# Weight chunk loads of the LSTM split into column halves, with new pacing waits on the load queue and new thresholds in the consumers

A Trainium2 kernel in raw Bass, reviewed for correctness before it was run.

## The reference

~~~python
import numpy as np
import jax
import jax.numpy as jnp
def _softmax(x, axis=-1):
    return jax.nn.softmax(x, axis=axis)
def _gelu(x):
    return jax.nn.gelu(x, approximate=True)
def _silu(x):
    return jax.nn.silu(x)
def _sigmoid(x):
    return jax.nn.sigmoid(x)
def _layernorm(x, axis=-1, eps=1e-05):
    m = jnp.mean(x, axis=axis, keepdims=True)
    v = jnp.var(x, axis=axis, keepdims=True)
    return (x - m) / jnp.sqrt(v + eps)
def _scatter_add(tgt, idx, src, axis=0):
    return tgt.at[idx].add(src)
def _segment_sum(src, seg, n):
    return jax.ops.segment_sum(src, seg, n)
kernel_name = 'mk_cond_resid_d2_seqx_r2_a05498'
def setup_inputs(seed: int=0):
    np.random.seed(seed)
    _w = jnp.asarray
    def _rec_inputs():
        import jax
        import jax.numpy as jnp
        _rk = jax.random.key(seed)
        x = -0.000125 + 0.9999 * jax.random.normal(jax.random.fold_in(_rk, 1), (32, 128, 512), jnp.float32)
        _lenS = 128 - jax.random.randint(jax.random.fold_in(_rk, 7), (32,), 0, max(1, 128 // 4) + 1, jnp.int32)
        _lenS2 = 128 - jax.random.randint(jax.random.fold_in(_rk, 8), (32,), 0, max(1, 128 // 4) + 1, jnp.int32)
        cond_1024 = -0.00493535 + 1.00056 * jax.random.normal(jax.random.fold_in(_rk, 11), (32, 512), jnp.float32)
        return (x, cond_1024)
    x, cond_1024 = _rec_inputs()
    def _L0_cond_setup():
        import jax, jax.numpy as jnp
        import numpy as np
        N, T, D, H = (64, 256, 512, 512)
        key = jax.random.key(seed)
        k1, k2, k3, k4 = jax.random.split(key, 4)
        x = jax.random.normal(k1, (N, T, D), dtype=jnp.float32)
        h0 = jax.random.normal(k2, (N, H), dtype=jnp.float32)
        Wx = jax.random.normal(k3, (D, H), dtype=jnp.float32) / np.sqrt(D)
        Wh = jax.random.normal(k4, (H, H), dtype=jnp.float32) / np.sqrt(H)
        b = jnp.zeros((H,), dtype=jnp.float32)
        return {'x': x, 'h0': h0, 'Wx': Wx, 'Wh': Wh, 'b': b}
    _L0_cond_all = _L0_cond_setup()
    _L0_cond_in = {k: v for k, v in _L0_cond_all.items() if k in ('Wx', 'Wh', 'b')}
    del _L0_cond_all
    def _L1_cond_setup():
        import jax, jax.numpy as jnp
        import numpy as np
        import math
        N, T, D, H = (64, 256, 512, 512)
        key = jax.random.key(seed)
        k1, k2, k3, k4 = jax.random.split(key, 4)
        x = jax.random.normal(k1, (N, T, D), dtype=jnp.float32)
        h0 = jax.random.normal(k2, (N, H), dtype=jnp.float32)
        Wx = jax.random.normal(k3, (D, 4 * H), dtype=jnp.float32) / math.sqrt(D)
        Wh = jax.random.normal(k4, (H, 4 * H), dtype=jnp.float32) / math.sqrt(H)
        b = jnp.zeros((4 * H,), dtype=jnp.float32)
        return {'x': x, 'h0': h0, 'Wx': Wx, 'Wh': Wh, 'b': b}
    _L1_cond_all = _L1_cond_setup()
    _L1_cond_in = {k: v for k, v in _L1_cond_all.items() if k in ('Wx', 'Wh', 'b')}
    del _L1_cond_all
    return {'x': x, 'cond_1024': cond_1024, 'L0_cond_Wx': _L0_cond_in['Wx'], 'L0_cond_Wh': _L0_cond_in['Wh'], 'L0_cond_b': _L0_cond_in['b'], 'L1_cond_Wx': _L1_cond_in['Wx'], 'L1_cond_Wh': _L1_cond_in['Wh'], 'L1_cond_b': _L1_cond_in['b']}
def reference(x, cond_1024, L0_cond_Wx, L0_cond_Wh, L0_cond_b, L1_cond_Wx, L1_cond_Wh, L1_cond_b):
    import jax
    import jax.numpy as jnp
    def _L0_cond_ref(x, h0, Wx, Wh, b):
        import jax, jax.numpy as jnp
        import numpy as np
        N, T, D, H = (64, 256, 512, 512)
        xW = jnp.einsum('ntd,dh->nth', x, Wx) + b
        xW_t = jnp.swapaxes(xW, 0, 1)
        def step(prev_h, xw):
            next_h = jnp.tanh(prev_h @ Wh + xw)
            return (next_h, next_h)
        _, h_t = jax.lax.scan(step, h0, xW_t)
        return jnp.swapaxes(h_t, 0, 1)
    def _L1_cond_ref(x, h0, Wx, Wh, b):
        import jax, jax.numpy as jnp
        import numpy as np
        import math
        N, T, D, H = (64, 256, 512, 512)
        Hdim = h0.shape[1]
        xW = jnp.einsum('ntd,dg->ntg', x, Wx) + b
        def step(carry, xw_t):
            prev_h, prev_c = carry
            a = xw_t + prev_h @ Wh
            i = jax.nn.sigmoid(a[:, :Hdim])
            f = jax.nn.sigmoid(a[:, Hdim:2 * Hdim])
            o = jax.nn.sigmoid(a[:, 2 * Hdim:3 * Hdim])
            g = jnp.tanh(a[:, 3 * Hdim:])
            next_c = f * prev_c + i * g
            next_h = o * jnp.tanh(next_c)
            return ((next_h, next_c), next_h)
        c0 = jnp.zeros_like(h0)
        _, hs = jax.lax.scan(step, (h0, c0), jnp.swapaxes(xW, 0, 1))
        return jnp.swapaxes(hs, 0, 1)
    x = x + _L0_cond_ref(x, cond_1024, L0_cond_Wx, L0_cond_Wh, L0_cond_b)
    x = x + _L1_cond_ref(x, cond_1024, L1_cond_Wx, L1_cond_Wh, L1_cond_b)
    return x
_drawn_inputs = setup_inputs
def setup_inputs(seed=0):
    import zlib
    import numpy as np
    out = dict(_drawn_inputs(seed))
    spreads = {'L0_cond_b': (0.0, 0.1), 'L1_cond_b': (0.0, 0.295)}
    factors = {}
    for name, (base, spread) in spreads.items():
        noise = np.random.default_rng([zlib.crc32(name.encode()), seed]).standard_normal(out[name].shape)
        drawn = base * np.exp(spread * noise) if base else spread * noise
        out[name] = jnp.asarray(drawn.astype(out[name].dtype))
    for name, factor in factors.items():
        out[name] = (out[name] * factor).astype(out[name].dtype)
    return out
~~~

## The kernel before

This version passed the check below.

Parts that the change does not touch are left out, as marked.

~~~python
from contextlib import ExitStack
import concourse.bass as bass
from concourse import mybir
ALU = mybir.AluOpType
ACT = mybir.ActivationFunctionType
F32 = mybir.dt.float32
F16 = mybir.dt.float16
BF16 = mybir.dt.bfloat16
I32 = mybir.dt.int32
P = 128
TG = 4
DMA = 16
LAG = 7
NX = 8
N0 = 2
S1 = 8
G1 = S1 // TG
S2 = 28
G2 = S2 // TG
S3 = 120
R0 = 16
RG = R0 // TG
RS = R0 + 2
def rnn_lstm_kernel(nc, x, h0, WxR, WhR, bR, WxL, WhL, bL, out):
    B, T, D = x.shape
    H = WhR.shape[0]
    J = H // P
    G = WhL.shape[1] // H
    GH = G * H
    GU = G * P
    NG = T // TG
    assert D == H and B * J == P and TG * B == P and J == TG and GU == 512 and B == 32
    ctx = ExitStack()
    with ctx:
        def sb(name, shape, dt=F32):
            return ctx.enter_context(nc.sbuf_tensor(name, shape, dt))
        def bank(name):
            return ctx.enter_context(nc.psum_tensor(name, [P, 512], F32))
        def sem(name):
            return ctx.enter_context(nc.semaphore(name))
        whl_raw = [sb(f"whl_raw{k}", [P, GH]) for k in range(J)]
        wxl_raw = [sb(f"wxl_raw{k}", [P, GH]) for k in range(J)]
        whl = [[sb(f"whl_hi{k}", [P, GH], F16) for k in range(J)], [sb(f"whl_lo{k}", [P, GH], F16) for k in range(J)]]
        wxl = [[sb(f"wxl_hi{k}", [P, GH], F16) for k in range(J)], [sb(f"wxl_lo{k}", [P, GH], F16) for k in range(J)]]
        wr_raw = [sb("whr_raw", [P, J * H]), sb("wxr_raw", [P, J * H])]
        wr = [[sb(f"whr_{part}", [P, J * H], F16) for part in ("hi", "lo")], [sb(f"wxr_{part}", [P, J * H], F16) for part in ("hi", "lo")]]
        bias_l = sb("bias_l", [P, GU])
        bias_r_0 = sb("bias_r_and_zeros", [P, 2 * P])
        bias_r = bias_r_0[:, 0:P]
        xb = [sb(f"xb{i}", [P, TG, P]) for i in range(NX)]
        xT = [sb(f"xT{i}", [P, J, TG, B]) for i in range(2)]
        x16 = [[sb(f"xT_{part}{i}", [P, J, P], F16) for i in range(2)] for part in ("hi", "lo")]
        yT = [sb(f"yT{i}", [P, J, TG, B]) for i in range(2)]
        xr = [sb(f"xr{i}", [P, P]) for i in range(2)]
        h0n = sb("h0n", [P, P])
        h0T = sb("h0T", [P, P])
        pre_r = sb("pre_r", [P, P])
        h_r = [sb(f"h_r{i}", [P, P]) for i in range(2)]
        hT_r = sb("hT_r", [P, J, B])
        hT_r_hi = sb("hT_r_hi", [P, J, B], F16)
# ... lines 61 to 96 left out
        OF_H, OF_X = 0, 1
        X_PEAK = 8
        R_PEAK = 8 + NG
        bias_rows_l, bias_rows_r, spread_j = pre_l[0:J, :], pre_r[0:J, :], gates[0:J, 0:P]
        yT.append(whl_raw[0][:, 0:TG * P].rearrange("p (k t b) -> p k t b", k=J, t=TG))
        y16 = [[whl_raw[3][:, (2 * part + i) * 2 * P:(2 * part + i + 1) * 2 * P].bitcast(F16).rearrange("p (k m) -> p k m", k=J)
                for i in range(2)] for part in (0, 1)]
        def t_halves(home):
            return [home[:, part * H * 2:(part + 1) * H * 2].bitcast(F16).rearrange("p (k n) -> p k n", k=2) for part in (0, 1)]
        tw = {n: t_halves(home) for n, home in zip((1, 2, 3, 4), (whl_raw[0], whl_raw[1], whl_raw[2], wr_raw[OF_X]))}
        yA = [wr_raw[OF_H][:, i * 8 * P:(i + 1) * 8 * P].rearrange("p (a k q b) -> p a k q b", a=8, k=2, q=2) for i in range(2)]
        yS = [[wxl_raw[0][:, (2 * part + i) * 448:(2 * part + i + 1) * 448].bitcast(F16) for i in range(2)] for part in (0, 1)]
        peak_row, peak_largest, peak_wide = wxl_raw[2][0:1, 0:4 * P], wxl_raw[2][0:1, 4 * P:4 * P + 4], wxl_raw[3][:, 0:4]
        HALF = 2 * P
        zeros, bias_diff, u2 = [wxl_raw[1][:, i * HALF:(i + 1) * HALF] for i in range(3)]
        in_21 = [wxl_raw[1][:, (3 + i) * HALF:(4 + i) * HALF] for i in range(2)]
        in_22 = [wxl_raw[1][:, (5 + i) * HALF:(6 + i) * HALF] for i in range(2)]
        ps_l = [bank(f"ps_l{i}") for i in range(4)]
        ps_pk = bank("ps_pk")
        ps_r = [bank("ps_r0"), bank("ps_r1")]
        s_h0 = sem("h0_loaded")
        s_wr = [sem("whr_loaded"), sem("wxr_loaded")]
        s_bias_r = sem("bias_r_loaded")
        s_bias_l = sem("bias_l_loaded")
        s_whl = [sem(f"whl_loaded{k}") for k in range(J)]
        s_wxl = [sem(f"wxl_loaded{k}") for k in range(J)]
        x_in = [sem(f"x_loaded{i}") for i in range(NX)]
        c_zero = sem("c_zeroed")
# ... lines 125 to 200 left out
        END = T + LAG
        EXCHANGE_R = 0
        EXCHANGE = {OF_H: 1, OF_X: 2}
        R_SCALE_AT = 3
        SCALE_AT = {OF_H: 5, OF_X: 9}
        BATCHES = [(G1, 2)] + [(g, 4) for g in range(4, NG, 4)]
        BY_PRODUCT = 3
        BATCH_AT = [10, 12] + [TG * g - 6 for g, _ in BATCHES[2:BY_PRODUCT]] + [TG * g - 7 for g, _ in BATCHES[BY_PRODUCT:]]
        PRODUCT_AT, TRANSFER_AT = BATCH_AT[:BY_PRODUCT], BATCH_AT[BY_PRODUCT:]
        EXCHANGE_BEHIND = {BATCHES[i][0] - 4: i for i in range(BY_PRODUCT, len(BATCHES))}
        TURN_X_AT = {2: 1, 4: 2}
        TURN_X_AT.update({4 * g - 4: g for g in range(3, NG)})
        PEAK_AT = {8: [2, 3], 9: [4], 10: [5], 11: [6, 7]}
        PEAK_AT.update({4 * g - 19: [g] for g in range(8, NG)})
        W_MAX_AT = {5: (OF_X, 0)}
        W_LOW_AT = {6: [(OF_H, 0)], 7: [(OF_H, 1), (OF_H, 2)], 8: [(OF_H, 3)], 10: [(OF_X, 0)], 11: [(OF_X, 1)], 12: [(OF_X, 2)], 13: [(OF_X, 3)]}
        R_LOW_AT = {14: OF_X, 15: OF_H}
        W_BOUND_AT = {0: [(OF_H, 0)], 1: [(OF_H, 1)], 3: [(OF_H, 2)], 4: [(OF_H, 3)], 6: [(OF_X, 1)], 7: [(OF_X, 2)], 8: [(OF_X, 3)]}
        W_HIGH_AT = {5: [(OF_H, 0)], 6: [(OF_H, 1)], 7: [(OF_H, 2), (OF_H, 3)], 10: [(OF_X, 0), (OF_X, 1)], 11: [(OF_X, 2)], 12: [(OF_X, 3)]}
        R_HIGH_AT = {11: OF_X, 13: OF_H}
        FIRST_PRODUCTS = 2
        LAST_PRODUCTS = 9
        STEP_0_AT = {2: [0], 3: [1], 4: [2], 5: [3]}
        Y_SCALE_AT = {6: 0, 8: 1}
        T_ORDER = (1, 3, 2, 4)
        T_MADE_AT = {15 + i: range(3 * i, min(3 * i + 3, 32)) for i in range(11)}
        T_HIGH_AT = {18: [(1, 0)], 20: [(1, 1)], 21: [(3, 0)], 22: [(3, 1)], 24: [(2, 0)], 25: [(2, 1)], 27: [(4, 0)], 28: [(4, 1)]}
        T_LOW_AT = {19: [(1, 0)], 21: [(1, 1)], 22: [(3, 0)], 23: [(3, 1)], 25: [(2, 0)], 26: [(2, 1)], 28: [(4, 0)], 29: [(4, 1)]}
        CONST_AT = 30
        W_STEPS = 5
        X_STEPS = 4
        R_STEPS = 6
# ... lines 233 to 241 left out
        IN_PAIRS = S2 + LAG - 1
# ... lines 243 to 248 left out
        def y_splits(s):
            return s // TG - G1 + 1 if s < S2 else G2 - G1 + (s - S2) // 2 + 1
        def batch_of(g):
            return 0 if g < 4 else g // 4
        def r_parts(halves, whole):
            rows = J // 2 * H
            dst, src = [v[:, rows:2 * rows].rearrange("p (k m n) -> p k m n", k=J // 2, m=2) for v in (halves, whole)]
            return [(halves[:, 0:rows], whole[:, 0:rows])] + [(dst[:, :, 1 - m, :], src[:, :, m, :]) for m in (0, 1)]
        def y_pair(v, t):
            return v.rearrange("p (a q b) -> p a q b", q=2, b=B)[:, :, t // 2, :]
        def y_pair_f32(g, t):
            return yA[g % 2][:, 1:8, :, t // 2, :].rearrange("p a k b -> p (a k) b")
        def t_block(n, chunk):
            rows = wxl_raw[chunk if n in (1, 3) else 2 + chunk]
            return rows[:, 0:GH // 2] if n in (1, 4) else rows[:, GH // 2:GH]
        raw = [whl_raw, wxl_raw]
        split = [whl, wxl]
        def wait(eng, s, value):
            if value > 0:
                eng.wait_ge(s, value)
        def group(step):
            return step // TG, step % TG
        def sliced_dram(t, first):
            v = t.rearrange("b t (j u) -> j b t u", j=J)
            return [v[j, :, first:first + TG, :] for j in range(J)]
        def chunk_rows(w, k):
            return w.rearrange("(p k) n -> k p n", k=J)[k]
        def by_chunk(v):
            return v.rearrange("p (l k) -> p k l", k=J)
        def quarter(j):
            return slice(j * B, (j + 1) * B)
        def input_product_done(eng, s):
            if s == 0:
                eng.wait_ge(lstm_mm, 1)
            elif s > 0:
                eng.wait_ge(xl_mm, s)
        def x_loaded(eng, g):
            eng.wait_ge(x_in[g % NX], DMA * J * (g // NX + 1))
        def store_last(eng, j):
            done = stored if j < 2 else stored_by_act
            eng.dma_start(sliced_dram(out, T - TG)[j][:, TG - 1, :], xb[(NG - 1) % NX][quarter(j), TG - 1, :]).then_inc(done, DMA)
        block = ctx.enter_context(nc.Block())
        def load_x(eng, g):
            for j, src in enumerate(sliced_dram(x, g * TG)):
                eng.dma_start(xb[g % NX][quarter(j), :, :], src).then_inc(x_in[g % NX], DMA)
        @block.sync
        def _(sp):
            def load_chunk(dst, w, k, loaded, behind):
                sp.wait_ge(behind, DMA)
                sp.dma_start(dst, chunk_rows(w, k)).then_inc(loaded, DMA)
            sp.dma_start(wr_raw[OF_X][:, :], WxR.rearrange("(p k) n -> p (k n)", k=J)).then_inc(s_wr[OF_X], DMA)
            sp.dma_start(wr_raw[OF_H][:, :], WhR.rearrange("(p k) n -> p (k n)", k=J)).then_inc(s_wr[OF_H], DMA)
            load_chunk(whl_raw[0][:, :], WhL, 0, s_whl[0], s_wr[OF_X])
            load_chunk(whl_raw[1][:, :], WhL, 1, s_whl[1], s_wr[OF_X])
            load_x(sp, 1)
            load_chunk(whl_raw[2][:, :], WhL, 2, s_whl[2], s_wr[OF_H])
            load_chunk(whl_raw[3][:, :], WhL, 3, s_whl[3], s_whl[0])
            load_x(sp, 2)
            load_chunk(wxl_raw[0][:, :], WxL, 0, s_wxl[0], s_whl[1])
            load_chunk(wxl_raw[1][:, :], WxL, 1, s_wxl[1], s_whl[2])
            load_chunk(wxl_raw[2][:, :], WxL, 2, s_wxl[2], s_whl[3])
            load_chunk(wxl_raw[3][:, :], WxL, 3, s_wxl[3], s_wxl[0])
            sp.wait_ge(s_wxl[2], DMA)
            load_x(sp, 3)
            for g in range(4, NX):
                load_x(sp, g)
            def peaks_to_row(i):
                first, count = BATCHES[i]
                sp.wait_ge(x_peaked, first + count - G1)
                if i == BY_PRODUCT:
                    sp.wait_ge(t_split, 8)
                wait(sp, row_reduced, i - BY_PRODUCT)
                sp.dma_start(peak_row,
                             peaks[:, X_PEAK + first:X_PEAK + first + count]).then_inc(row_loaded, DMA)
            def peaks_to_all(i):
                n = i - BY_PRODUCT
                sp.wait_ge(row_reduced, n + 1)
                wait(sp, scale_step, X_STEPS * (i - 1) + 1 if n > 0 else 0)
                sp.dma_start(peak_wide, peak_largest.unsqueeze(1).broadcast_to([1, P, 4])).then_inc(wide_loaded, DMA)
            for g in range(NG - 1):
                if g in EXCHANGE_BEHIND:
                    peaks_to_row(EXCHANGE_BEHIND[g])
                    peaks_to_all(EXCHANGE_BEHIND[g])
                sp.wait_ge(out_done, TG * (g + 1))
                for j, dst in enumerate(sliced_dram(out, g * TG)):
                    sp.dma_start(dst, xb[g % NX][quarter(j), :, :]).then_inc(stored, DMA)
                if g + NX < NG:
                    sp.wait_ge(stored, DMA * J * (g + 1))
                    load_x(sp, g + NX)
            sp.wait_ge(out_done, T - 1)
            for j, dst in enumerate(sliced_dram(out, T - TG)):
                sp.dma_start(dst[:, 0:TG - 1, :], xb[(NG - 1) % NX][quarter(j), 0:TG - 1, :]).then_inc(stored, DMA)
            sp.wait_ge(out_done, T)
            for j in (0, 1):
                store_last(sp, j)
            sp.wait_ge(stored, DMA * (J * (NG + 1) - 2))
            sp.wait_ge(stored_by_act, 2 * DMA)
        @block.gpsimd
        def _(pool):
            nc.gpsimd.memset(ident[:, :], 0.0).then_inc(ident_zero, 1)
            pool.wait_ge(ident_zero, 1)
            nc.gpsimd.affine_select(out=ident[:, :], in_=ident[:, :], compare_op=ALU.not_equal, fill=1.0, base=0,
                                    pattern=[[-1, P]], channel_multiplier=1).then_inc(ident_done, 1)
            nc.gpsimd.memset(ones[:, :], 1.0).then_inc(ones_done, 1)
            nc.gpsimd.memset(bias_r_0[:, P:2 * P], 0.0).then_inc(bias_r_zeros, 1)
            def add_out(s):
                g, t = group(s)
                pool.wait_ge(lstm_h, s + 1)
                if N0 <= s + 1 < T:
                    pool.wait_ge(lstm_lo, s + 2 - N0)
                nc.gpsimd.tensor_tensor(xb[g % NX][:, t, :], xb[g % NX][:, t, :], h_l[s % 2][:, :], ALU.add).then_inc(out_done, 1)
            def add_y(r):
# ... lines 361 to 370 left out
            def t_piece(i):
# ... lines 372 to 375 left out
                if i % 8 == 0:
                    wait(pool, t_made, i)
                top, bottom = wxl_raw[chunk], wxl_raw[2 + chunk]
                left, right = slice(cols, cols + HALF), slice(GH // 2 + cols, GH // 2 + cols + HALF)
                dst, a, b = {1: (top[:, left], top[:, right], top[:, left]),
                             3: (top[:, right], bottom[:, right], top[:, right]),
                             2: (bottom[:, right], bottom[:, right], top[:, left]),
                             4: (bottom[:, left], bottom[:, left], bottom[:, right])}[n]
                nc.gpsimd.tensor_tensor(dst, a, b, ALU.subtract).then_inc(t_made, 1)
            def constants():
                pool.wait_ge(t_split, 4)
# ... lines 387 to 449 left out
        def _(act):
# ... lines 451 to 486 left out
                act.wait_ge(yT_done, s + 2)
                act.wait_ge(y_blocks, 4 * ((s - S2) // 2 + 1))
                group_scales(act, g)
                act.wait_ge(t_split, 8)
                wait(act, pair_mm, (s - S2) // 2 - 3)
                nc.scalar.activation(y_pair(yS[0][g % 2], t), y_pair_f32(g, t), ACT.Copy,
                                     scale=g_scale[:, OF_X, g:g + 1]).then_inc(y_high, 1)
            def t_block_high(n, chunk):
                act.wait_ge(t_made, 8 * T_ORDER.index(n) + 4 * (chunk + 1))
                act.wait_ge(y_split, 1)
                if n == 4:
                    act.wait_ge(r_split, 6)
                    act.wait_ge(x_mm, R0)
                nc.scalar.activation(tw[n][0][:, chunk, :], t_block(n, chunk), ACT.Copy,
                                     scale=w_scale[:, OF_X:OF_X + 1]).then_inc(t_high, 1)
            def zero_first(p):
                s = pair_step(p)
                act.wait_ge(const_done, 2)
                act.wait_ge(lstm_pre, 2 * (s - 2))
                nc.scalar.activation(gates_psum(s, 0), zeros, ACT.Copy).then_inc(a_zeroed, 1)
            def bias_second(p):
                s = pair_step(p)
                act.wait_ge(lstm_pre, 2 * (s - 2))
                g, _ = group(s)
                nc.scalar.activation(gates_psum(s + 1, 1), bias_l[:, HALF:GU], ACT.Copy,
                                     scale=g_inverses[:, 0, g:g + 1]).then_inc(b_biased, 1)
            def copy_m1(p):
                s = pair_step(p)
                act.wait_ge(m1_mm, p + 1)
                nc.scalar.activation(gates_psum(s, 1), gates_psum(s, 0), ACT.Copy).then_inc(m1_copied, 1)
            def copy_m7(p):
                s = pair_step(p)
                act.wait_ge(m5_mm, p + 1)
                nc.scalar.activation(gates_psum(s + 1, 0), gates_psum(s + 1, 1), ACT.Copy).then_inc(m7_copied, 1)
            def take_u2(p):
                s = pair_step(p)
                g, _ = group(s)
                act.wait_ge(m6_mm, p + 1)
                wait(act, in_21_done, p)
                nc.scalar.activation(u2, gates_psum(s, 1), ACT.Copy, scale=unscale[:, g:g + 1]).then_inc(u2_out, 1)
            def take_u4(p):
                s = pair_step(p)
                g, _ = group(s)
                act.wait_ge(m5_mm, p + 1)
                act.wait_ge(lstm_pre, 2 * (s - 2))
                nc.scalar.activation(in_22[p % 2], gates_psum(s, 1), ACT.Copy, scale=unscale[:, g:g + 1]).then_inc(u4_out, 1)
            def weight_bound(of, k):
                act.wait_ge((s_whl, s_wxl)[of][k], DMA)
                nc.scalar.activation(split[of][1][k][:, :].bitcast(BF16), raw[of][k][:, :], ACT.Abs,
                                     accum_out=peaks[:, J * of + k:J * of + k + 1]).then_inc(w_peaked[of], 1)
            def rnn_weight_bound():
                act.wait_ge(s_wr[OF_H], DMA)
                nc.scalar.activation(wr[OF_H][1][:, :].bitcast(BF16), wr_raw[OF_H][:, :], ACT.Abs,
                                     accum_out=peaks[:, R_PEAK + OF_H:R_PEAK + OF_H + 1]).then_inc(r_peaked, 1)
            def weight_high(of, k):
                act.wait_ge(w_step[of], W_STEPS)
                nc.scalar.activation(split[of][0][k][:, :], raw[of][k][:, :], ACT.Copy,
                                     scale=w_scale[:, of:of + 1]).then_inc(w_high[of], 1)
            def rnn_weight_high(of):
                act.wait_ge(r_step, R_STEPS)
                for dst, src in r_parts(wr[of][0], wr_raw[of]):
                    nc.scalar.activation(dst, src, ACT.Copy, scale=r_scale[:, of:of + 1]).then_inc(r_high[of], 1)
            def other_half_out(r):
                g, t = group(r)
                act.wait_ge(rnn_mm, r + 1)
                act.wait_ge(rnn_pre, r - 1)
                nc.scalar.activation(xr[r % 2][0:64, :], ps_r[r % 2][64:128, P:2 * P], ACT.Copy, scale=unscale_r[64:128, g:g + 1])
                nc.scalar.activation(xr[r % 2][64:128, :], ps_r[r % 2][0:64, P:2 * P], ACT.Copy,
                                     scale=unscale_r[0:64, g:g + 1]).then_inc(r16_out, 1)
            def seed_r(r):
                g, t = group(r)
                act.wait_ge(rnn_pre, r - 1)
                group_scales(act, g)
                if r == RS:
                    act.wait_ge(bias_r_zeros, 1)
                nc.scalar.activation(ps_r[r % 2][:, 0:2 * P], bias_r_0[:, :], ACT.Copy,
                                     scale=g_inverses[:, 3, g:g + 1]).then_inc(r_seeded, 1)
            def rnn_h_hi(r):
                g = (r + 1) // TG
                act.wait_ge(rnn_hT, r + 2)
                act.wait_ge(rnn_mm, r + 1)
                group_scales(act, g)
                nc.scalar.activation(hT_r_hi[:, :, :], hT_r[:, :, :], ACT.Copy, scale=g_scale_r[:, OF_H, g:g + 1]).then_inc(rnn_hi, 1)
            def gate_values(s):
                act.wait_ge(lstm_pre, 2 * s + 1)
                nc.scalar.activation(gates[:, 0:2 * P], pre_l[:, 0:2 * P], ACT.Sigmoid).then_inc(lstm_act, 1)
                act.wait_ge(lstm_pre, 2 * s + 2)
                nc.scalar.activation(gates[:, 3 * P:GU], pre_l[:, 3 * P:GU], ACT.Tanh).then_inc(lstm_act, 1)
                nc.scalar.activation(gates[:, 2 * P:3 * P], pre_l[:, 2 * P:3 * P], ACT.Sigmoid).then_inc(lstm_act, 1)
            def cell_tanh(s):
                act.wait_ge(lstm_c, s + 1)
                nc.scalar.activation(tanh_c[:, :], c[:, :], ACT.Tanh).then_inc(lstm_act, 1)
            def rnn_tanh(r):
                act.wait_ge(rnn_pre, r + 1)
                wait(act, y_done, r - 1)
# ... lines 582 to 634 left out
        def _(dve):
# ... lines 636 to 702 left out
                    nc.vector.reciprocal(m_scale[:, :], m_unscale[:, :]).then_inc(m_step, 1)
                if of == OF_X:
                    dve.wait_ge(w_step[OF_H], W_STEPS)
                    unit_and_products(0, w_inverse, w_scale, 2.0 ** -12, done, W_STEPS)
            def rnn_weight_scale():
                dve.wait_ge(peaks_all, EXCHANGE_R + 1)
                nc.vector.tensor_scalar(r_peak[:, :], ps_pk[:, P:P + 2], 2.0 ** -60, None, ALU.max).then_inc(r_step, 1)
                dve.wait_ge(r_step, 1)
                nc.vector.tensor_scalar(r_power[:, :].bitcast(I32), r_peak[:, :].bitcast(I32), 0x7F800000, None,
                                        ALU.bitwise_and).then_inc(r_step, 1)
                dve.wait_ge(r_step, 2)
                nc.vector.tensor_scalar(r_inverse[:, :], r_power[:, :], 2.0 ** -14, None, ALU.mult).then_inc(r_step, 1)
                dve.wait_ge(r_step, 3)
                nc.vector.reciprocal(r_scale[:, :], r_inverse[:, :]).then_inc(r_step, 1)
                unit_and_products(3, r_inverse, r_scale, 2.0 ** -14, r_step, 4)
            def x_power(i):
                (first, count), done = BATCHES[i], scale_step
                cols = slice(first, first + count)
                if i < BY_PRODUCT:
                    dve.wait_ge(peaks_all, exchange_x(i) + 1)
                    all_peaks = ps_pk[:, P:P + count]
                else:
                    dve.wait_ge(wide_loaded, DMA * (i - BY_PRODUCT + 1))
                    all_peaks = peak_wide
                nc.vector.tensor_scalar(g_bound[:, cols], all_peaks, 1.0, None, ALU.add).then_inc(done, 1)
                dve.wait_ge(done, X_STEPS * i + 1)
                nc.vector.tensor_scalar(g_power[:, cols].bitcast(I32), g_bound[:, cols].bitcast(I32), 0x7F800000, None,
                                        ALU.bitwise_and).then_inc(done, 1)
            def scales(i, done, step):
                first, count = BATCHES[i]
                cols, shape = slice(first, first + count), [P, 6, count]
                nc.vector.tensor_tensor(g_products[:, :, cols], g_power[:, cols].unsqueeze(1).broadcast_to(shape),
                                        factors[:, :].unsqueeze(2).broadcast_to(shape), ALU.mult).then_inc(done, 1)
                dve.wait_ge(done, step + 1)
                nc.vector.reciprocal(g_inverses[:, :, cols], g_products[:, :, cols]).then_inc(done, 1)
            def reduce_row(i):
                n = i - BY_PRODUCT
                dve.wait_ge(row_loaded, DMA * (n + 1))
                wait(dve, wide_loaded, DMA * n)
                nc.vector.tensor_reduce(peak_largest, peak_row.rearrange("o (p c) -> o c p", c=4), mybir.AxisListType.X,
                                        ALU.max).then_inc(row_reduced, 1)
            def x_scale(i):
                dve.wait_ge(w_step[OF_X], W_STEPS + 2)
                dve.wait_ge(scale_step, X_STEPS * i + 2)
                dve.wait_ge(r_step, R_STEPS)
                scales(i, scale_step, X_STEPS * i + 2)
            def weight_max(of, k):
                dve.wait_ge((s_whl, s_wxl)[of][k], DMA)
                nc.vector.tensor_reduce(peaks[:, J * of + k:J * of + k + 1], raw[of][k][:, :], mybir.AxisListType.X, ALU.max,
                                        apply_absolute_value=True).then_inc(w_peaked[of], 1)
            def rnn_weight_peak():
                dve.wait_ge(s_wr[OF_X], DMA)
                nc.vector.tensor_reduce(peaks[:, R_PEAK + OF_X:R_PEAK + OF_X + 1], wr_raw[OF_X][:, :], mybir.AxisListType.X, ALU.max,
                                        apply_absolute_value=True).then_inc(r_peaked, 1)
            def rnn_weight_low(of):
                dve.wait_ge(r_high[of], 3)
                for (dst, src), (high, _) in zip(r_parts(wr[of][1], wr_raw[of]), r_parts(wr[of][0], wr_raw[of])):
                    nc.vector.scalar_tensor_tensor(out=dst, in0=src, scalar=r_scale[:, of:of + 1],
                                                   in1=high, op0=ALU.mult, op1=ALU.subtract).then_inc(r_split, 1)
            def weight_low(of, k):
                dve.wait_ge(w_high[of], k + 1)
                nc.vector.scalar_tensor_tensor(out=split[of][1][k][:, :], in0=raw[of][k][:, :], scalar=w_scale[:, of:of + 1],
                                               in1=split[of][0][k][:, :], op0=ALU.mult, op1=ALU.subtract).then_inc(w_split[of], 1)
            def t_block_low(n, chunk):
                dve.wait_ge(t_high, 2 * T_ORDER.index(n) + chunk + 1)
                nc.vector.scalar_tensor_tensor(out=tw[n][1][:, chunk, :], in0=t_block(n, chunk), scalar=w_scale[:, OF_X:OF_X + 1],
                                               in1=tw[n][0][:, chunk, :], op0=ALU.mult, op1=ALU.subtract).then_inc(t_split, 1)
            def unscale_l(s):
                g, _ = group(s)
                return 1.0 if s < N0 else m_unscale[:, :] if s < S1 else unscale[:, g:g + 1]
            def cell(s):
                if s == 0:
                    dve.wait_ge(bias_done, 2)
                if s < S3:
                    dve.wait_ge(lstm_mm, s + 1)
                else:
                    dve.wait_ge(lstm_if_mm, s - S3 + 1)
                added = [bias_l[:, 0:HALF], bias_l[:, HALF:GU]]
                if s >= S2 and s % 2:
                    p = (s - S2) // 2
                    added = [in_21[p % 2], in_22[p % 2]]
                    dve.wait_ge(in_21_done, p + 1)
                    dve.wait_ge(u4_out, p + 1)
                for half in (0, 1):
                    if half == 1 and s >= S3:
                        dve.wait_ge(lstm_mm, s + 1)
                    nc.vector.scalar_tensor_tensor(out=pre_l[:, half * HALF:(half + 1) * HALF], in0=gates_psum(s, half),
                                                   scalar=unscale_l(s),
                                                   in1=added[half], op0=ALU.mult, op1=ALU.add).then_inc(lstm_pre, 1)
                dve.wait_ge(lstm_act, 4 * s + 1)
                if s == 0:
                    dve.wait_ge(c_zero, 1)
                wait(dve, lstm_c, s)
                nc.vector.tensor_tensor(fc[:, :], gates[:, P:2 * P], c[:, :], ALU.mult).then_inc(lstm_fc, 1)
                dve.wait_ge(lstm_act, 4 * s + 2)
# ... lines 798 to 878 left out
                    if R0 <= k < T:
                        rnn_h_lo(k - 1)
                    hidden(k - LAG)
                if k in PRODUCT_AT:
                    spread(exchange_x(BATCH_AT.index(k)), BATCHES[BATCH_AT.index(k)][1])
                if k - 1 in TRANSFER_AT:
                    reduce_row(BATCH_AT.index(k - 1))
                if k == SCALE_AT[OF_X]:
                    spread(EXCHANGE[OF_X], J)
                for of, chunk in W_LOW_AT.get(k, []):
                    weight_low(of, chunk)
                if LAG <= k < R0:
                    rnn_add(k)
                if R0 <= k < T:
                    rnn_add_r16(k)
                if k in R_LOW_AT:
                    rnn_weight_low(R_LOW_AT[k])
                if LAG <= k and k in TURN_X_AT:
                    turn_x(TURN_X_AT[k])
                for g in PEAK_AT.get(k, []):
                    peak_of_x(g)
                for n_t, chunk in T_LOW_AT.get(k, []):
                    t_block_low(n_t, chunk)
                if t == 0 and G1 <= n - 1 < G2:
                    y_lo(n - 1)
                if S2 <= k - 3 < T and k % 2:
                    y_pair_lo(k - 3)
                if t == 2 and RG <= n + 1 < NG:
                    x16_lo(n + 1)
                if LAG <= k < T:
                    rnn_turn(k)
                if k == SCALE_AT[OF_X]:
                    weight_scale(OF_X)
                if k - 1 in PRODUCT_AT:
                    x_power(BATCH_AT.index(k - 1))
                    x_scale(BATCH_AT.index(k - 1))
                if k - 2 in TRANSFER_AT:
                    x_power(BATCH_AT.index(k - 2))
                    x_scale(BATCH_AT.index(k - 2))
        @block.tensor
        def _(pe):
            def gate_slice(w, j):
                return w[:, :].rearrange("p (g j u) -> p j g u", j=J, u=P)[:, j, :, :]
            def step_0_recurrent(chunks):
                pe.wait_ge(h0_turned, 1)
                pe.wait_ge(bias_done, 1)
                for k in chunks:
                    pe.wait_ge(s_whl[k], DMA)
                    for j in range(J):
                        nc.tensor.matmul(ps_l[0][quarter(j), :], h0T[:, k * B:(k + 1) * B], gate_slice(whl_raw[k], j),
                                         start=(k == 0), stop=False)
            def step_0_input(k):
                pe.wait_ge(yT_done, 1)
                pe.wait_ge(s_wxl[k], DMA)
                for j in range(J):
                    last = nc.tensor.matmul(ps_l[0][quarter(j), :], yT[0][:, k, 0, :], gate_slice(wxl_raw[k], j),
                                            start=False, stop=(k == J - 1))
                if k == J - 1:
                    last.then_inc(lstm_mm, 1)
            def recurrent_l(s):
                if s < N0:
                    pe.wait_ge(lstm_hT, s)
                    for k in range(J):
                        for j in range(J):
                            last = nc.tensor.matmul(ps_l[s % 4][quarter(j), :], hT_l[:, k, :], gate_slice(whl_raw[k], j),
                                                    start=False, stop=(k == J - 1))
                    last.then_inc(lstm_mm, 1)
                    return
                m = s + 1 - N0
                if m == 1:
                    pe.wait_ge(w_split[OF_H], J)
                pe.wait_ge(lstm_hT_hi, m)
                for h_part, w_part in ((0, 0), (0, 1), (1, 0)):
                    if h_part == 1:
                        pe.wait_ge(lstm_hT_lo, m)
                    for k in range(J):
                        for j in range(J):
                            last = nc.tensor.matmul(ps_l[s % 4][quarter(j), :], (hT_hi, hT_lo)[h_part][:, k, :],
                                                    gate_slice(whl[w_part][k], j), start=False,
                                                    stop=(h_part == 1 and k == J - 1), skip_group_check=(s >= S2))
                last.then_inc(lstm_mm, 1)
            def recurrent_halves(s):
                m = s + 1 - N0
                def parts_of(half, *parts):
                    for h_part, w_part in parts:
                        for k in range(J):
                            for j in range(J):
                                last = nc.tensor.matmul(gates_psum(s, half)[quarter(j), :], (hT_hi, hT_lo)[h_part][:, k, :],
                                                        gate_slice(whl[w_part][k], j)[:, 2 * half:2 * half + 2, :], start=False,
                                                        stop=(h_part == 1 and k == J - 1), skip_group_check=True)
                    return last
                pe.wait_ge(lstm_hT_hi, m)
                parts_of(0, (0, 0), (0, 1))
                parts_of(1, (0, 0), (0, 1))
                pe.wait_ge(lstm_hT_lo, m)
                parts_of(0, (1, 0)).then_inc(lstm_if_mm, 1)
                parts_of(1, (1, 0)).then_inc(lstm_mm, 1)
            def product_l(s):
                g, t = group(s)
                wait(pe, lstm_pre, 2 * (s - 1))
                if s == 1:
                    pe.wait_ge(bias_done, 2)
                if s < S1:
# ... lines 982 to 985 left out
                    for k in range(J):
                        for j in range(J):
                            last = nc.tensor.matmul(ps_l[s % 4][quarter(j), :], y_turned(g)[:, k, t, :], gate_slice(wxl_raw[k], j),
                                                    start=(k == 0), stop=False)
                    last.then_inc(xl_mm, 1)
# ... lines 991 to 1002 left out
            def block_product(p, n, parts, done=None):
# ... lines 1004 to 1007 left out
                for y_part, w_part, k in parts:
                    stationary = yS[y_part][g % 2].rearrange("p (a k q b) -> p a k q b", a=7, k=2, q=2)[:, block, k, t // 2, :]
                    if n == 1:
                        weights = wxl[w_part][k][:, 0:GH // 2]
                    elif n == 2:
                        weights = wxl[w_part][2 + k][:, 0:GH // 2]
                    elif n == 3:
                        weights = wxl[w_part][2 + k][:, GH // 2:GH]
                    else:
                        weights = tw[{4: 4, 5: 1, 6: 2, 7: 3}[n]][w_part][:, k, :]
# ... lines 1018 to 1023 left out
            ALL = [(0, 0, 0), (0, 0, 1), (0, 1, 0), (0, 1, 1), (1, 0, 0), (1, 0, 1)]
# ... lines 1025 to 1050 left out
            def product_r(r):
                g, t = group(r)
                if r == 0:
                    pe.wait_ge(s_wr[OF_X], DMA)
                if t == 0:
                    pe.wait_ge(x_turned, g + 1)
# ... lines 1057 to 1062 left out
            def recurrent_r(r):
                if r == 0:
                    pe.wait_ge(s_wr[OF_H], DMA)
                pe.wait_ge(rnn_hT, r + 1)
                for k in range(J):
# ... lines 1068 to 1198 left out
_INS = ["x", "cond_1024", "L0_cond_Wx", "L0_cond_Wh", "L0_cond_b", "L1_cond_Wx", "L1_cond_Wh", "L1_cond_b"]
def kernel(**inputs):
# ... lines 1201 to 1205 left out
    for name in _INS:
        a = np.ascontiguousarray(inputs[name])
        arrays[f"in_{name}"] = a
        args.append(nc.dram_tensor(f"in_{name}", a.shape, mybir.dt.from_np(a.dtype), kind="ExternalInput").ap())
    shape = inputs["x"].shape
    out = nc.dram_tensor("out_0", shape, F32, kind="ExternalOutput").ap()
# ... lines 1212 to 1215 left out
~~~

## The change

Each LSTM weight chunk is now fetched as two column halves of 1024 floats per partition rather than one DMA of 2048. The SP queue is paced more finely: a chunk's first half goes out once the chunk two places ahead has landed, and its second half once half of the chunk just ahead has landed. This keeps the transfers flowing in order, so the chunk needed next arrives sooner without the queue being flooded. Consumers wait for both halves through `CHUNK = 2 * DMA`, and x groups 4 to 7 are held back until the last weight chunk is in.

~~~diff
--- before.py
+++ after.py
@@ -9,8 +9,9 @@
 I32 = mybir.dt.int32
 P = 128
 TG = 4
 DMA = 16
+CHUNK = 2 * DMA
 LAG = 7
 NX = 8
 N0 = 2
 S1 = 8
@@ -292,25 +293,29 @@
             for j, src in enumerate(sliced_dram(x, g * TG)):
                 eng.dma_start(xb[g % NX][quarter(j), :, :], src).then_inc(x_in[g % NX], DMA)
         @block.sync
         def _(sp):
-            def load_chunk(dst, w, k, loaded, behind):
-                sp.wait_ge(behind, DMA)
-                sp.dma_start(dst, chunk_rows(w, k)).then_inc(loaded, DMA)
+            def load_chunk(of, k, two_ahead, ahead):
+                rows, loaded = chunk_rows((WhL, WxL)[of], k), (s_whl, s_wxl)[of][k]
+                sp.wait_ge(*two_ahead)
+                sp.dma_start(raw[of][k][:, 0:GH // 2], rows[:, 0:GH // 2]).then_inc(loaded, DMA)
+                sp.wait_ge(ahead, DMA)
+                sp.dma_start(raw[of][k][:, GH // 2:GH], rows[:, GH // 2:GH]).then_inc(loaded, DMA)
             sp.dma_start(wr_raw[OF_X][:, :], WxR.rearrange("(p k) n -> p (k n)", k=J)).then_inc(s_wr[OF_X], DMA)
             sp.dma_start(wr_raw[OF_H][:, :], WhR.rearrange("(p k) n -> p (k n)", k=J)).then_inc(s_wr[OF_H], DMA)
-            load_chunk(whl_raw[0][:, :], WhL, 0, s_whl[0], s_wr[OF_X])
-            load_chunk(whl_raw[1][:, :], WhL, 1, s_whl[1], s_wr[OF_X])
+            load_chunk(OF_H, 0, (s_wr[OF_X], DMA), s_wr[OF_X])
+            load_chunk(OF_H, 1, (s_wr[OF_H], DMA), s_whl[0])
             load_x(sp, 1)
-            load_chunk(whl_raw[2][:, :], WhL, 2, s_whl[2], s_wr[OF_H])
-            load_chunk(whl_raw[3][:, :], WhL, 3, s_whl[3], s_whl[0])
+            load_chunk(OF_H, 2, (s_whl[0], CHUNK), s_whl[1])
+            load_chunk(OF_H, 3, (s_whl[1], CHUNK), s_whl[2])
             load_x(sp, 2)
-            load_chunk(wxl_raw[0][:, :], WxL, 0, s_wxl[0], s_whl[1])
-            load_chunk(wxl_raw[1][:, :], WxL, 1, s_wxl[1], s_whl[2])
-            load_chunk(wxl_raw[2][:, :], WxL, 2, s_wxl[2], s_whl[3])
-            load_chunk(wxl_raw[3][:, :], WxL, 3, s_wxl[3], s_wxl[0])
-            sp.wait_ge(s_wxl[2], DMA)
+            load_chunk(OF_X, 0, (s_whl[2], CHUNK), s_whl[3])
+            load_chunk(OF_X, 1, (s_whl[3], CHUNK), s_wxl[0])
+            load_chunk(OF_X, 2, (s_wxl[0], CHUNK), s_wxl[1])
+            load_chunk(OF_X, 3, (s_wxl[1], CHUNK), s_wxl[2])
+            sp.wait_ge(s_wxl[2], CHUNK)
             load_x(sp, 3)
+            sp.wait_ge(s_wxl[3], CHUNK)
             for g in range(4, NX):
                 load_x(sp, g)
             def peaks_to_row(i):
                 first, count = BATCHES[i]
@@ -530,9 +535,9 @@
                 act.wait_ge(m5_mm, p + 1)
                 act.wait_ge(lstm_pre, 2 * (s - 2))
                 nc.scalar.activation(in_22[p % 2], gates_psum(s, 1), ACT.Copy, scale=unscale[:, g:g + 1]).then_inc(u4_out, 1)
             def weight_bound(of, k):
-                act.wait_ge((s_whl, s_wxl)[of][k], DMA)
+                act.wait_ge((s_whl, s_wxl)[of][k], CHUNK)
                 nc.scalar.activation(split[of][1][k][:, :].bitcast(BF16), raw[of][k][:, :], ACT.Abs,
                                      accum_out=peaks[:, J * of + k:J * of + k + 1]).then_inc(w_peaked[of], 1)
             def rnn_weight_bound():
                 act.wait_ge(s_wr[OF_H], DMA)
@@ -746,9 +751,9 @@
                 dve.wait_ge(scale_step, X_STEPS * i + 2)
                 dve.wait_ge(r_step, R_STEPS)
                 scales(i, scale_step, X_STEPS * i + 2)
             def weight_max(of, k):
-                dve.wait_ge((s_whl, s_wxl)[of][k], DMA)
+                dve.wait_ge((s_whl, s_wxl)[of][k], CHUNK)
                 nc.vector.tensor_reduce(peaks[:, J * of + k:J * of + k + 1], raw[of][k][:, :], mybir.AxisListType.X, ALU.max,
                                         apply_absolute_value=True).then_inc(w_peaked[of], 1)
             def rnn_weight_peak():
                 dve.wait_ge(s_wr[OF_X], DMA)
@@ -922,15 +927,15 @@
             def step_0_recurrent(chunks):
                 pe.wait_ge(h0_turned, 1)
                 pe.wait_ge(bias_done, 1)
                 for k in chunks:
-                    pe.wait_ge(s_whl[k], DMA)
+                    pe.wait_ge(s_whl[k], CHUNK)
                     for j in range(J):
                         nc.tensor.matmul(ps_l[0][quarter(j), :], h0T[:, k * B:(k + 1) * B], gate_slice(whl_raw[k], j),
                                          start=(k == 0), stop=False)
             def step_0_input(k):
                 pe.wait_ge(yT_done, 1)
-                pe.wait_ge(s_wxl[k], DMA)
+                pe.wait_ge(s_wxl[k], CHUNK)
                 for j in range(J):
                     last = nc.tensor.matmul(ps_l[0][quarter(j), :], yT[0][:, k, 0, :], gate_slice(wxl_raw[k], j),
                                             start=False, stop=(k == J - 1))
                 if k == J - 1:
~~~

## The check

The check is the build for the chip, then a run in the instruction-level simulator with its race detector on. The run must end, and the outputs must be finite and agree with the reference within bounds. The ways it can end:

A. it passes
B. a data race: two accesses to the same memory (SBUF, PSUM or DRAM) that nothing orders, a PSUM bank conflict among them
C. a semaphore race: a wait that different increments can meet, or an increment or clear that is not ordered with a wait and can change what the wait sees
D. deadlock or hang: instructions wait on each other for ever, whether the build finds the cycle, the simulator stops, or the run times out
E. NaN or inf turns up in an output or on the way
F. wrong values: finite, but they differ from the reference by more than the check allows
G. a read of memory that was never written or still holds another tile's data, or an access out of bounds
H. the build refuses the kernel: no space, an operand or instruction that the hardware rules do not allow, or a check of the builder such as low-precision accumulation
I. the chip stops the program with an error

## The review, before the run

**Semaphore counts.** Each `s_whl[k]` and `s_wxl[k]` now receives two DMA completions of 16, so its total is 32. The shown consumers all moved to the total: `weight_bound`, `weight_max`, `step_0_recurrent` and `step_0_input` wait for `CHUNK`. A count of 32 needs both halves complete, so their order does not matter there. `weight_high`, `weight_low` and the later raw-weight matmuls follow these waits through `w_peaked`/`w_step`, or through program order on the PE. Parts of the kernel are not shown, so a stale `DMA` threshold there cannot be excluded, but none appears in the visible text.

**Pacing waits, the least trusted place.** `load_chunk` issues the first half, executes `sp.wait_ge(ahead, DMA)`, then issues the second half. Both halves do `.then_inc(loaded, DMA)` on the same semaphore. In order:
- Chunk 0: after `s_wr[OF_X] >= 16`, both halves go out to `s_whl[0]`. Its `ahead` is `s_wr[OF_X]`, which has one DMA behind it, so that wait is clean.
- Chunk 1: after `s_wr[OF_H] >= 16`, the first half goes out to `s_whl[1]`. Then comes `wait_ge(s_whl[0], 16)`. At this point both halves of chunk 0 have been issued and neither has been waited for. The semaphore can reach 32, and the wait asks for 16.
- That 16 can come from the first half, from the second half, or from a mix of partial engine completions.

The second half of chunk 0 is not ordered behind the first. The wait between them is on `s_wr[OF_X]`, which was already satisfied. Sharing the SP queue does not help. The Trainium skill, "DMA: Bandwidth & Descriptors", says that completion is not FIFO per issuing engine. It also says that two in-flight DMAs on one semaphore can fill each other's count, and asks for one semaphore per in-flight slot.

The same shape repeats for every later chunk. `s_whl[1]`, `s_whl[2]`, `s_whl[3]`, `s_wxl[0]`, `s_wxl[1]` and `s_wxl[2]` are each waited at 16 with two DMAs outstanding, which makes seven such waits in all.

No datum depends on these waits; they only throttle, so numbers would survive. A detector that asks which increments satisfy a wait still has no single answer at the first one.

The earlier version had no such wait in the visible code. Each weight semaphore had one DMA. `x_in` is waited at `DMA * J * (g // NX + 1)`, and `stored` at `DMA * J * (g + 1)`. Those are the full counts issued so far.

**Data races on the raw buffers.** The two halves write disjoint columns, `0:GH // 2` and `GH // 2:GH`, and readers wait for 32. The later aliases (`y16`, `tw`, `yS`, `peak_row`) sit behind the weight split chains, which are unchanged. Safe.

**Deadlock.** Every wait in `load_chunk` targets a DMA already issued on the same queue. `(s_wxl[1], CHUNK)` for chunk 7 and the final `s_wxl[2]` and `s_wxl[3]` waits at 32 are all reachable. Groups 4 to 7 only start later. Safe.

**Shapes and bounds.** `GH` is 2048, so each half is [128, 1024] fp32 with a contiguous 4 KiB run per partition, and source and destination match. The `[k]` view of `chunk_rows` slices columns normally. `raw`, `OF_H` and `OF_X` are defined before the block. Safe.

**Uninitialised reads, numerics, build rules.** Both halves together cover every column. The arithmetic is untouched, and there is no new tile, bank or dtype. Safe.

**Remaining doubt.** If the checker treats DMAs of one issuing queue as completing in order, the waits at 16 mean "first half landed" and the version passes.

Chances: A 0.22, B 0.03, C 0.70, D 0.01, E 0.01, F 0.01, G 0.01, H 0.01, I 0.00.

Forecast: C.

## The result

The version failed with a semaphore race.

~~~text
SemaphoreRace: SP (I-61) waits for semaphore $105 whl_loaded0 >= 16, which can be met by SP (I-55) (incremented it to 16) and also by SP (I-57) (incremented it to 32): on hardware the wait may pass after either.
~~~

## The repair

A later version passed the same check. Against the failing version:

~~~diff
--- before.py
+++ after.py
@@ -4,19 +4,18 @@
 ALU = mybir.AluOpType
 ACT = mybir.ActivationFunctionType
 F32 = mybir.dt.float32
 F16 = mybir.dt.float16
 BF16 = mybir.dt.bfloat16
 I32 = mybir.dt.int32
 P = 128
 TG = 4
 DMA = 16
-CHUNK = 2 * DMA
 LAG = 7
 NX = 8
 N0 = 2
 S1 = 8
 G1 = S1 // TG
 S2 = 28
 G2 = S2 // TG
 S3 = 120
 R0 = 16
@@ -113,20 +112,20 @@
         in_21 = [wxl_raw[1][:, (3 + i) * HALF:(4 + i) * HALF] for i in range(2)]
         in_22 = [wxl_raw[1][:, (5 + i) * HALF:(6 + i) * HALF] for i in range(2)]
         ps_l = [bank(f"ps_l{i}") for i in range(4)]
         ps_pk = bank("ps_pk")
         ps_r = [bank("ps_r0"), bank("ps_r1")]
         s_h0 = sem("h0_loaded")
         s_wr = [sem("whr_loaded"), sem("wxr_loaded")]
         s_bias_r = sem("bias_r_loaded")
         s_bias_l = sem("bias_l_loaded")
-        s_whl = [sem(f"whl_loaded{k}") for k in range(J)]
-        s_wxl = [sem(f"wxl_loaded{k}") for k in range(J)]
+        s_half = [[sem(f"{w}_half_loaded{k}") for k in range(J)] for w in ("whl", "wxl")]
+        s_rest = [[sem(f"{w}_rest_loaded{k}") for k in range(J)] for w in ("whl", "wxl")]
         x_in = [sem(f"x_loaded{i}") for i in range(NX)]
         c_zero = sem("c_zeroed")
         spread_j_done = sem("spread_j_done")
         bias_mm = sem("bias_product")
         bias_done = sem("bias_spread")
         h0_turned = sem("h0_turned")
         w_peaked = [sem("whl_peaked"), sem("wxl_peaked")]
         ident_zero = sem("ident_zeroed")
         ident_done = sem("ident_done")
@@ -277,50 +276,53 @@
         def by_chunk(v):
             return v.rearrange("p (l k) -> p k l", k=J)
         def quarter(j):
             return slice(j * B, (j + 1) * B)
         def input_product_done(eng, s):
             if s == 0:
                 eng.wait_ge(lstm_mm, 1)
             elif s > 0:
                 eng.wait_ge(xl_mm, s)
+        def chunk_loaded(eng, of, k):
+            eng.wait_ge(s_half[of][k], DMA)
+            eng.wait_ge(s_rest[of][k], DMA)
         def x_loaded(eng, g):
             eng.wait_ge(x_in[g % NX], DMA * J * (g // NX + 1))
         def store_last(eng, j):
             done = stored if j < 2 else stored_by_act
             eng.dma_start(sliced_dram(out, T - TG)[j][:, TG - 1, :], xb[(NG - 1) % NX][quarter(j), TG - 1, :]).then_inc(done, DMA)
         block = ctx.enter_context(nc.Block())
         def load_x(eng, g):
             for j, src in enumerate(sliced_dram(x, g * TG)):
                 eng.dma_start(xb[g % NX][quarter(j), :, :], src).then_inc(x_in[g % NX], DMA)
         @block.sync
         def _(sp):
             def load_chunk(of, k, two_ahead, ahead):
-                rows, loaded = chunk_rows((WhL, WxL)[of], k), (s_whl, s_wxl)[of][k]
-                sp.wait_ge(*two_ahead)
-                sp.dma_start(raw[of][k][:, 0:GH // 2], rows[:, 0:GH // 2]).then_inc(loaded, DMA)
+                rows = chunk_rows((WhL, WxL)[of], k)
+                sp.wait_ge(two_ahead, DMA)
+                sp.dma_start(raw[of][k][:, 0:GH // 2], rows[:, 0:GH // 2]).then_inc(s_half[of][k], DMA)
                 sp.wait_ge(ahead, DMA)
-                sp.dma_start(raw[of][k][:, GH // 2:GH], rows[:, GH // 2:GH]).then_inc(loaded, DMA)
+                sp.dma_start(raw[of][k][:, GH // 2:GH], rows[:, GH // 2:GH]).then_inc(s_rest[of][k], DMA)
             sp.dma_start(wr_raw[OF_X][:, :], WxR.rearrange("(p k) n -> p (k n)", k=J)).then_inc(s_wr[OF_X], DMA)
             sp.dma_start(wr_raw[OF_H][:, :], WhR.rearrange("(p k) n -> p (k n)", k=J)).then_inc(s_wr[OF_H], DMA)
-            load_chunk(OF_H, 0, (s_wr[OF_X], DMA), s_wr[OF_X])
-            load_chunk(OF_H, 1, (s_wr[OF_H], DMA), s_whl[0])
+            load_chunk(OF_H, 0, s_wr[OF_X], s_wr[OF_X])
+            load_chunk(OF_H, 1, s_wr[OF_H], s_half[OF_H][0])
             load_x(sp, 1)
-            load_chunk(OF_H, 2, (s_whl[0], CHUNK), s_whl[1])
-            load_chunk(OF_H, 3, (s_whl[1], CHUNK), s_whl[2])
+            load_chunk(OF_H, 2, s_rest[OF_H][0], s_half[OF_H][1])
+            load_chunk(OF_H, 3, s_rest[OF_H][1], s_half[OF_H][2])
             load_x(sp, 2)
-            load_chunk(OF_X, 0, (s_whl[2], CHUNK), s_whl[3])
-            load_chunk(OF_X, 1, (s_whl[3], CHUNK), s_wxl[0])
-            load_chunk(OF_X, 2, (s_wxl[0], CHUNK), s_wxl[1])
-            load_chunk(OF_X, 3, (s_wxl[1], CHUNK), s_wxl[2])
-            sp.wait_ge(s_wxl[2], CHUNK)
+            load_chunk(OF_X, 0, s_rest[OF_H][2], s_half[OF_H][3])
+            load_chunk(OF_X, 1, s_rest[OF_H][3], s_half[OF_X][0])
+            load_chunk(OF_X, 2, s_rest[OF_X][0], s_half[OF_X][1])
+            load_chunk(OF_X, 3, s_rest[OF_X][1], s_half[OF_X][2])
+            sp.wait_ge(s_rest[OF_X][2], DMA)
             load_x(sp, 3)
-            sp.wait_ge(s_wxl[3], CHUNK)
+            sp.wait_ge(s_rest[OF_X][3], DMA)
             for g in range(4, NX):
                 load_x(sp, g)
             def peaks_to_row(i):
                 first, count = BATCHES[i]
                 sp.wait_ge(x_peaked, first + count - G1)
                 if i == BY_PRODUCT:
                     sp.wait_ge(t_split, 8)
                 wait(sp, row_reduced, i - BY_PRODUCT)
                 sp.dma_start(peak_row,
@@ -530,19 +532,19 @@
                 wait(act, in_21_done, p)
                 nc.scalar.activation(u2, gates_psum(s, 1), ACT.Copy, scale=unscale[:, g:g + 1]).then_inc(u2_out, 1)
             def take_u4(p):
                 s = pair_step(p)
                 g, _ = group(s)
                 act.wait_ge(m5_mm, p + 1)
                 act.wait_ge(lstm_pre, 2 * (s - 2))
                 nc.scalar.activation(in_22[p % 2], gates_psum(s, 1), ACT.Copy, scale=unscale[:, g:g + 1]).then_inc(u4_out, 1)
             def weight_bound(of, k):
-                act.wait_ge((s_whl, s_wxl)[of][k], CHUNK)
+                chunk_loaded(act, of, k)
                 nc.scalar.activation(split[of][1][k][:, :].bitcast(BF16), raw[of][k][:, :], ACT.Abs,
                                      accum_out=peaks[:, J * of + k:J * of + k + 1]).then_inc(w_peaked[of], 1)
             def rnn_weight_bound():
                 act.wait_ge(s_wr[OF_H], DMA)
                 nc.scalar.activation(wr[OF_H][1][:, :].bitcast(BF16), wr_raw[OF_H][:, :], ACT.Abs,
                                      accum_out=peaks[:, R_PEAK + OF_H:R_PEAK + OF_H + 1]).then_inc(r_peaked, 1)
             def weight_high(of, k):
                 act.wait_ge(w_step[of], W_STEPS)
                 nc.scalar.activation(split[of][0][k][:, :], raw[of][k][:, :], ACT.Copy,
@@ -746,19 +748,19 @@
                 wait(dve, wide_loaded, DMA * n)
                 nc.vector.tensor_reduce(peak_largest, peak_row.rearrange("o (p c) -> o c p", c=4), mybir.AxisListType.X,
                                         ALU.max).then_inc(row_reduced, 1)
             def x_scale(i):
                 dve.wait_ge(w_step[OF_X], W_STEPS + 2)
                 dve.wait_ge(scale_step, X_STEPS * i + 2)
                 dve.wait_ge(r_step, R_STEPS)
                 scales(i, scale_step, X_STEPS * i + 2)
             def weight_max(of, k):
-                dve.wait_ge((s_whl, s_wxl)[of][k], CHUNK)
+                chunk_loaded(dve, of, k)
                 nc.vector.tensor_reduce(peaks[:, J * of + k:J * of + k + 1], raw[of][k][:, :], mybir.AxisListType.X, ALU.max,
                                         apply_absolute_value=True).then_inc(w_peaked[of], 1)
             def rnn_weight_peak():
                 dve.wait_ge(s_wr[OF_X], DMA)
                 nc.vector.tensor_reduce(peaks[:, R_PEAK + OF_X:R_PEAK + OF_X + 1], wr_raw[OF_X][:, :], mybir.AxisListType.X, ALU.max,
                                         apply_absolute_value=True).then_inc(r_peaked, 1)
             def rnn_weight_low(of):
                 dve.wait_ge(r_high[of], 3)
                 for (dst, src), (high, _) in zip(r_parts(wr[of][1], wr_raw[of]), r_parts(wr[of][0], wr_raw[of])):
@@ -922,25 +924,25 @@
                     x_scale(BATCH_AT.index(k - 2))
         @block.tensor
         def _(pe):
             def gate_slice(w, j):
                 return w[:, :].rearrange("p (g j u) -> p j g u", j=J, u=P)[:, j, :, :]
             def step_0_recurrent(chunks):
                 pe.wait_ge(h0_turned, 1)
                 pe.wait_ge(bias_done, 1)
                 for k in chunks:
-                    pe.wait_ge(s_whl[k], CHUNK)
+                    chunk_loaded(pe, OF_H, k)
                     for j in range(J):
                         nc.tensor.matmul(ps_l[0][quarter(j), :], h0T[:, k * B:(k + 1) * B], gate_slice(whl_raw[k], j),
                                          start=(k == 0), stop=False)
             def step_0_input(k):
                 pe.wait_ge(yT_done, 1)
-                pe.wait_ge(s_wxl[k], CHUNK)
+                chunk_loaded(pe, OF_X, k)
                 for j in range(J):
                     last = nc.tensor.matmul(ps_l[0][quarter(j), :], yT[0][:, k, 0, :], gate_slice(wxl_raw[k], j),
                                             start=False, stop=(k == J - 1))
                 if k == J - 1:
                     last.then_inc(lstm_mm, 1)
             def recurrent_l(s):
                 if s < N0:
                     pe.wait_ge(lstm_hT, s)
                     for k in range(J):
~~~

## Which parts matter

Each of these was run through the same check:

- the repair without its part at lines 13 to 13 (from `CHUNK = 2 * DMA`) of the failing version: passed the check

## Why

The change puts two DMAs on each LSTM weight semaphore. In `load_chunk`, both halves end in `.then_inc(loaded, DMA)`, and `loaded` is `(s_whl, s_wxl)[of][k]`. The semaphore therefore goes from 0 to 16 to 32.

The fault is a wait at the intermediate value, `sp.wait_ge(ahead, DMA)`, when `ahead` is one of these semaphores. The order on SP is as follows:

1. `load_chunk(OF_H, 0, (s_wr[OF_X], DMA), s_wr[OF_X])` waits on `s_wr[OF_X]` before each half and issues both. The second of these waits is for a value already reached, so it does not order the second half behind the first.
2. `load_chunk(OF_H, 1, (s_wr[OF_H], DMA), s_whl[0])` waits for `s_wr[OF_H]` and issues its first half. It then waits for `s_whl[0] >= 16`.

At that wait both DMAs on `s_whl[0]` have been issued, and no earlier wait has covered either one. The wait is meant to say that the first half of chunk 0 has landed. The count of 16 can equally come from the second half.

This is the tool's message. It names `whl_loaded0 >= 16`, one increment to 16 and one to 32. This is the only wait at 16 on that semaphore in the printed code, since all others ask for `CHUNK`.

The six later calls have the same shape with `s_whl[1]`, `s_whl[2]`, `s_whl[3]`, `s_wxl[0]`, `s_wxl[1]` and `s_wxl[2]`. The tool text names only the first.

The waits at `CHUNK` are sound. Only two increments of 16 exist per semaphore, so 32 needs both. The version before the change put one DMA on each LSTM weight semaphore, so a wait at 16 had a single meaning there.

The repair replaces `s_whl` and `s_wxl` with `s_half` and `s_rest`. The lines that remove the fault are:
- the two semaphore declarations;
- `.then_inc(s_half[of][k], DMA)` and `.then_inc(s_rest[of][k], DMA)`;
- the call arguments that make `ahead` a member of `s_half`.

Each semaphore then has exactly one DMA, and a wait at 16 can be met only by that DMA. This is a cure: the wait now states which half has landed.

`chunk_loaded` and its callers in `weight_bound`, `weight_max`, `step_0_recurrent` and `step_0_input` follow from the split. They keep the old meaning, both halves in, with two waits at 16 in place of one at 32. They were not faulty before.

From `load_chunk(OF_H, 2, ...)` on, the `two_ahead` waits now name only `s_rest`. Where that chunk's first half matters, it was already waited for as `ahead` in the call before. SP's last wait for a weight chunk, on `s_rest[OF_X][3]`, no longer names `s_half[OF_X][3]`. The DMAs directly behind it are loads into `xb`.

Removing `CHUNK = 2 * DMA` is tidying: the run without that part passed, so it has nothing to do with the fault. No other part of the repair was tested by leaving it out.

A smaller edit would raise the seven `ahead` waits to `CHUNK` (not run). It would give up the half-chunk pacing.

The repair deletes the names `s_whl` and `s_wxl` and still passes. This makes a further use of them in the left-out lines unlikely. The evidence does not settle whether the detector would have reported the other six waits once the first was fixed.

## On a chip

Wrong values are unlikely on a chip: the ambiguous waits only pace SP's next load, into another chunk's tensor, and the printed readers of the raw weights wait for 32 or come after such a wait. The wait could still pass before the first half has fully landed, because "DMA: Bandwidth & Descriptors" in the Trainium skill says that completions on one queue are not FIFO and that two in-flight DMAs can fill each other's count. The harm would then be to pacing alone; this rests on that page and the printed code, as no chip run is shown.

## The review in hindsight

The review chose the right letter and named the very wait that the tool reported first. The deciding step was to ask, at `wait_ge(s_whl[0], 16)`, which DMAs on that semaphore were outstanding: "both halves of chunk 0 have been issued and neither has been waited for". It also saw that the wait between the two halves, on `s_wr[OF_X]`, was already satisfied and so ordered nothing.

It separated this from a data race by noting that readers wait for 32 and that the waits at 16 "only throttle". That matches the result, a semaphore race with no data race reported. Its remaining doubt, that the checker might treat one queue's DMAs as completing in order, is answered by the message: two SP increments were taken as alternatives. No real flaw appears in the steps that led to the forecast.

## What to carry to other kernels

When one transfer is split into several DMAs, list every wait on its semaphore and the increments issued but not yet waited for at that point. A wait for the full total of all DMAs that can be in flight on the semaphore is met only when all of them have finished, but a wait for a partial total while two DMAs are in flight does not say which one landed, even when one engine issued both. If a partial arrival must be observed, give each in-flight DMA its own semaphore. Check waits that only pace a queue as strictly as those that guard data, since the race detector rejected such a wait here.
